# A change to a kernel

A Trainium2 kernel in Tile for eight cores. Each change is traced through the code before it is run; then its result is given, and at the end why.

## The inputs

From the reference program:

~~~python
kernel_name = 'mk_seq_preln_d1_jaxref_r4_fe9ed5'
_drawn_inputs = setup_float32
def setup_float32(seed: int=0):
    np.random.seed(seed)
    _w = jnp.asarray
    def _L0_attn_setup():
        import jax, jax.numpy as jnp
        import numpy as np
        MODEL_DIM = 256
        NUM_HEADS = 16
        HEAD_DIM = MODEL_DIM // NUM_HEADS
        WINDOW_SIZE = 64
        BATCH = 1
        SEQ_LEN = 1024
        def local_causal_bias(seq_len, window_size, dtype):
            i = jnp.arange(seq_len)[:, None]
            j = jnp.arange(seq_len)[None, :]
            allowed = (j <= i) & (j > i - window_size)
            neg_inf = jnp.array(-jnp.inf, dtype=dtype)
            return jnp.where(allowed, jnp.array(0.0, dtype=dtype), neg_inf)
        key = jax.random.key(0)
        k_h, k_q, k_k, k_v, k_o = jax.random.split(key, 5)
        s = 1.0 / np.sqrt(MODEL_DIM)
        hidden = jax.random.normal(k_h, (BATCH, SEQ_LEN, MODEL_DIM), dtype=jnp.float32)
        Wq = jax.random.normal(k_q, (MODEL_DIM, MODEL_DIM), dtype=jnp.float32) * s
        Wk = jax.random.normal(k_k, (MODEL_DIM, MODEL_DIM), dtype=jnp.float32) * s
        Wv = jax.random.normal(k_v, (MODEL_DIM, MODEL_DIM), dtype=jnp.float32) * s
        Wo = jax.random.normal(k_o, (MODEL_DIM, MODEL_DIM), dtype=jnp.float32) * s
        return {'hidden': hidden, 'Wq': Wq, 'Wk': Wk, 'Wv': Wv, 'Wo': Wo}
    _L0_attn_in = _L0_attn_setup()
    def _L0_ffn_setup():
        import jax, jax.numpy as jnp
        import numpy as np
        EPS = 1e-05
        def _quantize(W):
            gamma = jnp.mean(jnp.abs(W))
            return jnp.clip(jnp.round(W / (gamma + EPS)), -1.0, 1.0)
        key = jax.random.key(0)
        k_x, k_w1, k_b1, k_w2, k_b2 = jax.random.split(key, 5)
        n_embd = 256
        d_ff = 4 * n_embd
        B, S = (4, 1024)
        bound1 = 1.0 / np.sqrt(n_embd)
        bound2 = 1.0 / np.sqrt(d_ff)
        x = jax.random.normal(k_x, (B, S, n_embd), dtype=jnp.float32)
        W1 = jax.random.uniform(k_w1, (d_ff, n_embd), jnp.float32, -bound1, bound1)
        b1 = jax.random.uniform(k_b1, (d_ff,), jnp.float32, -bound1, bound1)
        W2 = jax.random.uniform(k_w2, (n_embd, d_ff), jnp.float32, -bound2, bound2)
        b2 = jax.random.uniform(k_b2, (n_embd,), jnp.float32, -bound2, bound2)
        return {'x': x, 'W1': W1, 'b1': b1, 'W2': W2, 'b2': b2}
    _L0_ffn_in = _L0_ffn_setup()
    _d = {'L0_attn_hidden': _L0_attn_in['hidden'], 'L0_attn_Wq': _L0_attn_in['Wq'], 'L0_attn_Wk': _L0_attn_in['Wk'], 'L0_attn_Wv': _L0_attn_in['Wv'], 'L0_attn_Wo': _L0_attn_in['Wo'], 'L0_ffn_W1': _L0_ffn_in['W1'], 'L0_ffn_b1': _L0_ffn_in['b1'], 'L0_ffn_W2': _L0_ffn_in['W2'], 'L0_ffn_b2': _L0_ffn_in['b2']}
    _x0 = _d['L0_attn_hidden']
    _d['L0_attn_hidden'] = jax.random.normal(jax.random.fold_in(jax.random.key(0), 1), (4, 2048, 256), dtype=_x0.dtype)
    del _x0
    return _d
def setup_float32(seed=0):
    import zlib
    import numpy as np
    out = dict(_drawn_inputs(seed))
    spreads = {}
    factors = {'L0_ffn_b1': 22.137, 'L0_ffn_b2': 64.0}
    for name, (base, spread) in spreads.items():
        noise = np.random.default_rng([zlib.crc32(name.encode()), seed]).standard_normal(out[name].shape)
        drawn = base * np.exp(spread * noise) if base else spread * noise
        out[name] = jnp.asarray(drawn.astype(out[name].dtype))
    for name, factor in factors.items():
        out[name] = (out[name] * factor).astype(out[name].dtype)
    return out
def setup_inputs():
    return {k: jnp.asarray(v).astype(jnp.bfloat16) for k, v in setup_float32(0).items()}
~~~

## The kernel

This version passes the check below.

~~~python
import numpy as np
import concourse.bass as bass
import concourse.tile as tile
from concourse import mybir
BF = mybir.dt.bfloat16
F32 = mybir.dt.float32
ALU = mybir.AluOpType
ACT = mybir.ActivationFunctionType
EPS = 1e-5
NEG = -1e30
def input_shard_spec():
    return {"L0_attn_hidden": (("core_a", "core_b"), None, None)}
def kernel(tc, ins, outs):
    nc = tc.nc
    hid = ins["L0_attn_hidden"]
    out = outs[0]
    V, S, G, T = nc.vector, nc.scalar, nc.gpsimd, nc.tensor
    i = np.arange(64)[:, None]
    j = np.arange(128)[None, :]
    ok = np.where(j < 64, j > i, (j - 64) <= i)
    ok0 = np.where(j < 64, False, (j - 64) <= i)
    mk = np.tile(np.where(ok, 0.0, NEG), (2, 1))
    mk0 = np.tile(np.where(ok0, 0.0, NEG), (2, 1))
    p = np.arange(128)[:, None]
    hm = ((p // 16) % 4 == np.arange(4)[None, :]).astype(np.float32)
    id64 = np.tile(np.eye(64), (2, 1))
    ident = np.eye(128, dtype=np.float32)
    consts = np.concatenate([ident, -ident, hm, id64, mk], axis=1).astype(np.float32)
    NCON = consts.shape[1]
    con_d = nc.inline_tensor(consts, name="own_consts")
    first_d = nc.inline_tensor(np.stack([mk0, mk]).astype(np.float32), name="own_first")
    pid = nc.sync.partition_id()
    h = pid % 2
    with tc.sbuf_pool(name="w", bufs=1) as wp, tc.sbuf_pool(name="wk", bufs=3) as wk, \
            tc.psum_pool(name="ps", bufs=2) as pp:
        con32 = wp.tile([128, NCON], F32, name="con32")
        S.dma_start(out=con32[:], in_=con_d[:, :])
        xa = wp.tile([128, 8, 256], BF, name="xa")
        xh = wp.tile([64, 256], BF, name="xh")
        fm32 = wp.tile([128, 128], F32, name="fm32")
        nc.sync.dma_start(out=xh[:], in_=hid[0, bass.ds(h * 960, 64), :])
        for c in range(4):
            nc.sync.dma_start(out=xa[:, 2 * c:2 * c + 2, :],
                              in_=hid[0, bass.ds(h * 1024 + c * 256, 256), :].rearrange("(p i) d -> p i d", p=128))
            if c == 0:
                nc.sync.dma_start(out=fm32[:], in_=first_d[bass.ds(h, 1), :, :].rearrange("o p i -> p (o i)"))
        wn = {}
        for nm in ("Wk", "Wq", "Wv", "Wo"):
            wn[nm] = wp.tile([128, 2, 256], BF, name="n" + nm)
            S.dma_start(out=wn[nm][:], in_=ins["L0_attn_" + nm].rearrange("(t p) d -> p t d", p=128))
        w1n = wp.tile([128, 8, 256], BF, name="w1n")
        S.dma_start(out=w1n[:], in_=ins["L0_ffn_W1"].rearrange("(t p) d -> p t d", p=128))
        w2n = wp.tile([128, 2, 1024], BF, name="w2n")
        S.dma_start(out=w2n[:], in_=ins["L0_ffn_W2"].rearrange("(t p) d -> p t d", p=128))
        b1r = wp.tile([8, 128], BF, name="b1r")
        S.dma_start(out=b1r[:], in_=ins["L0_ffn_b1"].rearrange("(t p) -> t p", p=128))
        b2r = wp.tile([128, 256], BF, name="b2r")
        S.dma_start(out=b2r[:], in_=ins["L0_ffn_b2"].rearrange("(o p) -> o p", o=1).broadcast_to([128, 256]))
        con = wp.tile([128, NCON], BF, name="con")
        V.tensor_copy(out=con[:], in_=con32[:])
        idt, nidt = con[:, 0:128], con[:, 128:256]
        hmask = con32[:, 256:260]
        id64t = con[:, 260:324]
        mkt = con[:, 324:452]
        mk0t = wp.tile([128, 128], BF, name="mk0t")
        G.tensor_copy(out=mk0t[:], in_=fm32[:])
        ones32 = wp.tile([128, 128], F32, name="ones32")
        G.memset(ones32[:], 1.0)
        ones1c = wp.tile([128, 1], BF, name="ones1c")
        G.memset(ones1c[:], 1.0)
        mhalf = wp.tile([128, 4], F32, name="mhalf")
        G.memset(mhalf[:], -0.5)
        def mmtile(shape, dt=F32, nm="mm"):
            return pp.tile(shape, dt, tag="mm", bufs=2, name=nm)
        def cp(eng, o, i_):
            if eng is S:
                S.copy(out=o, in_=i_)
            else:
                eng.tensor_copy(out=o, in_=i_)
        wT = {}
        def wprep(nm, eng):
            wT[nm] = wp.tile([128, 2, 256], BF, name="T" + nm)
            ps = mmtile([128, 2, 256], BF)
            for dt in range(2):
                for et in range(2):
                    if nm == "Wo":
                        src = wop[:, et, dt, :]
                    else:
                        src = wn[nm][:, et, dt * 128:(dt + 1) * 128]
                    T.transpose(ps[:, dt, et * 128:(et + 1) * 128], src, idt)
            cp(eng, wT[nm][:], ps[:])
        def ln_stats(tiles, mv, n, rstd):
            for k, t in enumerate(tiles):
                st = wk.tile([128, 6], F32, name="st")
                V.bn_stats(out=st[:n], in_=t)
                V.bn_aggr(out=mv[:n, k, :], in_=st[:n])
            k = len(tiles)
            G.tensor_scalar(out=rstd[:n, 0:k], in0=mv[:n, 0:k, 1], scalar1=EPS, scalar2=None, op0=ALU.add)
            G.tensor_tensor(out=rstd[:n, 0:k], in0=rstd[:n, 0:k], in1=mhalf[:n, 0:k], op=ALU.pow)
        xT = wp.tile([128, 2, 1088], BF, name="xT")
        def ln1(tiles, n, col0):
            k_ = len(tiles)
            mv = wk.tile([128, 2, 2], F32, name="mv")
            rstd = wk.tile([128, 2], F32, name="rstd")
            ln_stats(tiles, mv, n, rstd)
            ps = mmtile([128, 2, 256], BF)
            for k, t in enumerate(tiles):
                xn = wk.tile([128, 256], BF, name="xn")
                V.tensor_scalar(out=xn[:n], in0=t, scalar1=mv[:n, k, 0:1], scalar2=rstd[:n, k:k + 1],
                                op0=ALU.subtract, op1=ALU.mult)
                for dt in range(2):
                    T.transpose(ps[:, dt, k * 128:k * 128 + n], xn[:n, dt * 128:(dt + 1) * 128], idt[:n, :n])
            w = (k_ - 1) * 128 + n
            if k_ == 1:
                cp(V, xT[:, :, col0:col0 + w], ps[:, :, :w])
            else:
                cp(S, xT[:, :, col0:col0 + w].rearrange("d t (p k) -> d t p k", k=2),
                   ps[:].rearrange("d t (k p) -> d t p k", k=2))
        q4 = wp.tile([128, 2, 4, 1024], BF, name="q4")
        kT = wp.tile([128, 2, 1088], BF, name="kT")
        vw = wp.tile([128, 8, 2, 8, 33], BF, name="vw")
        G.memset(vw[:, :, 0, :, 32:33], 1.0)
        vh = wp.tile([64, 9, 8, 33], BF, name="vh")
        G.memset(vh[:, :, :, 32:33], 1.0)
        def kproj(c0, n):
            ps = mmtile([128, 2, 256])
            for et in range(2):
                for dt in range(2):
                    T.matmul(ps[:, et, :n], wT["Wk"][:, dt, et * 128:(et + 1) * 128], xT[:, dt, c0:c0 + n],
                             start=dt == 0, stop=dt == 1)
            cp(S, kT[:, :, c0:c0 + n], ps[:, :, :n])
        def qproj(c0, n):
            ps = mmtile([128, 2, 256])
            for et in range(2):
                for dt in range(2):
                    T.matmul(ps[:, et, :n], wT["Wq"][:, dt, et * 128:(et + 1) * 128], xT[:, dt, 64 + c0:64 + c0 + n],
                             start=dt == 0, stop=dt == 1)
            qT = wk.tile([128, 2, 256], BF, name="qT")
            cp(S, qT[:], ps[:])
            for hh in range(4):
                V.tensor_scalar(out=q4[:, :, hh, c0:c0 + n], in0=qT[:],
                                                   scalar1=hmask[:, hh:hh + 1], scalar2=None, op0=ALU.mult)
        def vproj(s0, n):
            ps = mmtile([128, 2, 8, 32])
            for u in range(n):
                for dt in range(2):
                    T.matmul(ps[:, u], xT[:, dt, 128 * (s0 + u):128 * (s0 + u) + 128], wT["Wv"][:, dt, :],
                             start=dt == 0, stop=dt == 1)
            cp(S, vw[:, s0:s0 + n, 0, :, 0:32], ps[:, :n])
        def vhalf(s0):
            ps = mmtile([64, 8, 32])
            for dt in range(2):
                T.matmul(ps[:], xT[:, dt, 128 * s0:128 * s0 + 64], wT["Wv"][:, dt, :], start=dt == 0, stop=dt == 1)
            cp(S, vh[:, s0, :, 0:32], ps[:])
        def vshift(s0, n):
            nc.sync.dma_start(out=vw[0:64, s0:s0 + n, 1, :, :], in_=vw[64:128, s0:s0 + n, 0, :, :])
            if n > 1:
                nc.sync.dma_start(out=vw[64:128, s0:s0 + n - 1, 1, :, :], in_=vw[0:64, s0 + 1:s0 + n, 0, :, :])
            nc.sync.dma_start(out=vw[64:128, s0 + n - 1, 1, :, :], in_=vh[:, s0 + n, :, :])
        ss = wp.tile([128, 2], F32, name="ss")
        thr = wp.tile([128, 2], F32, name="thr")
        nthr = wp.tile([128, 2], F32, name="nthr")
        wa = wp.tile([128, 2, 2048], BF, name="wa")
        wb = wp.tile([128, 2, 2048], BF, name="wb")
        w1T = wp.tile([128, 2, 1024], BF, name="w1T")
        w2T = wp.tile([128, 8, 256], BF, name="w2T")
        b1T = wp.tile([128, 8], F32, name="b1T")
        def ffn_quant():
            for k, w in ((0, w1n), (1, w2n)):
                V.tensor_scalar(out=wa[:, k, :].bitcast(mybir.dt.uint16),
                                in0=w[:].rearrange("p t d -> p (t d)").bitcast(mybir.dt.uint16),
                                scalar1=0x7FFF, scalar2=None, op0=ALU.bitwise_and)
            ps = mmtile([128, 2])
            for k in range(2):
                for jj in range(16):
                    T.matmul(ps[:, k:k + 1], wa[:, k, jj * 128:(jj + 1) * 128], ones1c[:], start=jj == 0, stop=jj == 15)
            V.tensor_copy(out=ss[:], in_=ps[:])
            ps = mmtile([128, 2])
            T.matmul(ps[:], ones32[:], ss[:], start=True, stop=True)
            V.tensor_scalar(out=thr[:], in0=ps[:], scalar1=0.5 / 262144.0, scalar2=0.5 * EPS, op0=ALU.mult, op1=ALU.add)
            V.tensor_scalar(out=nthr[:], in0=thr[:], scalar1=-1.0, scalar2=None, op0=ALU.mult)
            for k, w in ((0, w1n), (1, w2n)):
                wf = w[:].rearrange("p t d -> p (t d)")
                V.tensor_scalar(out=wa[:, k, :], in0=wf, scalar1=thr[:, k:k + 1], scalar2=None, op0=ALU.is_gt)
                V.tensor_scalar(out=wb[:, k, :], in0=wf, scalar1=nthr[:, k:k + 1], scalar2=None, op0=ALU.is_lt)
        def ffn_wt():
            for dt in range(2):
                for g in range(2):
                    ps = mmtile([128, 512])
                    for jj in range(4):
                        o = (g * 4 + jj) * 256 + dt * 128
                        T.matmul(ps[:, jj * 128:(jj + 1) * 128], wa[:, 0, o:o + 128], idt, start=True, stop=False)
                        T.matmul(ps[:, jj * 128:(jj + 1) * 128], wb[:, 0, o:o + 128], nidt, start=False, stop=True)
                    cp(S, w1T[:, dt, g * 512:(g + 1) * 512], ps[:])
            for g in range(4):
                ps = mmtile([128, 512])
                for jj in range(4):
                    ft, dh = g * 2 + jj // 2, jj % 2
                    o = dh * 1024 + ft * 128
                    T.matmul(ps[:, jj * 128:(jj + 1) * 128], wa[:, 1, o:o + 128], idt, start=True, stop=False)
                    T.matmul(ps[:, jj * 128:(jj + 1) * 128], wb[:, 1, o:o + 128], nidt, start=False, stop=True)
                cp(S, w2T[:, 2 * g:2 * g + 2, :].rearrange("f t d -> f (t d)"), ps[:])
            ps = mmtile([128, 8], BF)
            T.transpose(ps[:], b1r[:], idt[:8, :8])
            V.tensor_copy(out=b1T[:], in_=ps[:])
        rl = wp.tile([128, 16, 8], F32, name="rl")
        aT = wp.tile([128, 2, 1024], BF, name="aT")
        def attn(t):
            pst = mmtile([128, 2, 2, 64], BF, nm="aTps")
            pv = pp.tile([128, 2, 512], F32, tag="pv", bufs=1, name="pv")
            pvv = pv[:, :, 0:264].rearrange("q b (r c) -> q b r c", c=33)
            for b in (2 * t, 2 * t + 1):
                sc = pp.tile([128, 2, 2, 4, 64], F32, tag="sc", bufs=2, name="sc")
                m = mk0t if b == 0 else mkt
                for r in range(2):
                    rs = slice(64 * r, 64 * r + 64)
                    T.matmul(sc[:, r].rearrange("k e h q -> k (e h) q"), m[rs, :],
                             id64t[rs, :].unsqueeze(1).broadcast_to([64, 8, 64]), start=True, stop=False)
                for et in range(2):
                    for r in range(2):
                        rs = slice(64 * r, 64 * r + 64)
                        T.matmul(sc[:, r, et], kT[rs, et, 64 * b:64 * b + 128], q4[rs, et, :, 64 * b:64 * b + 64],
                                 start=False, stop=et == 1)
                P = wk.tile([128, 16, 64], BF, name="P")
                S.activation(out=P[:].rearrange("k h q -> k (h q)"), in_=sc[:].rearrange("k r e h q -> k (r e h q)"),
                             func=ACT.Exp, scale=0.25)
                for pr in range(8):
                    hd = 2 * pr
                    sl = ((hd // 4) % 2) * 8 + (hd // 8) * 4 + hd % 4
                    T.matmul(pvv[:, b % 2, pr, :], P[:, sl:sl + 2, :].rearrange("k h q -> k (h q)"),
                             vw[:, b // 2, b % 2, pr, :], start=True, stop=True)
            V.reciprocal(out=rl[:, 2 * t:2 * t + 2, :], in_=pvv[:, :, :, 32])
            a = wk.tile([128, 2, 8, 16], BF, name="a")
            for u in range(2):
                rs = slice(64 * u, 64 * u + 64)
                V.tensor_tensor(out=a[rs], in0=pvv[rs, :, :, 16 * u:16 * u + 16],
                                in1=rl[rs, 2 * t:2 * t + 2, :].unsqueeze(3).broadcast_to([64, 2, 8, 16]), op=ALU.mult)
            for b in range(2):
                T.transpose(pst[:, b].rearrange("e u q -> e (u q)"), a[:, b].rearrange("q r k -> q (r k)"), idt)
            cp(V, aT[:, :, 128 * t:128 * t + 128].rearrange("e u (b q) -> e b u q", b=2), pst[:])
        x1 = wp.tile([128, 8, 256], F32, name="x1")
        x2T = wp.tile([128, 2, 1024], BF, name="x2T")
        def post(t):
            ps = mmtile([128, 256])
            for u in range(2):
                T.matmul(ps[:], aT[:, u, 256 * (t // 2) + t % 2:256 * (t // 2) + t % 2 + 255:2], wT["Wo"][:, u, :], start=u == 0, stop=u == 1)
            V.tensor_tensor(out=x1[:, t, :], in0=ps[:], in1=xa[:, t, :], op=ALU.add)
            mv = wk.tile([128, 1, 2], F32, name="mv2")
            rstd = wk.tile([128, 1], F32, name="rstd2")
            ln_stats([x1[:, t, :]], mv, 128, rstd)
            xn = wk.tile([128, 256], BF, name="xn2")
            V.tensor_scalar(out=xn[:], in0=x1[:, t, :], scalar1=mv[:, 0, 0:1], scalar2=rstd[:, 0:1],
                            op0=ALU.subtract, op1=ALU.mult)
            G.tensor_tensor(out=x1[:, t, :], in0=x1[:, t, :], in1=b2r[:], op=ALU.add)
            ps = mmtile([128, 2, 128], BF)
            for dt in range(2):
                T.transpose(ps[:, dt, :], xn[:, dt * 128:(dt + 1) * 128], idt)
            cp(V, x2T[:, :, t * 128:(t + 1) * 128], ps[:])
        def ffn(t0, nt, yt):
            n = nt * 128
            hT = wk.tile([128, 8, 512], BF, name="hT", bufs=2)
            for ft in range(8):
                ps = mmtile([128, 512])
                for dt in range(2):
                    T.matmul(ps[:, :n], w1T[:, dt, ft * 128:(ft + 1) * 128], x2T[:, dt, t0 * 128:t0 * 128 + n],
                             start=dt == 0, stop=dt == 1)
                if ft % 2:
                    S.activation(out=hT[:, ft, :n], in_=ps[:, :n], func=ACT.Relu, bias=b1T[:, ft:ft + 1])
                else:
                    V.tensor_scalar(out=hT[:, ft, :n], in0=ps[:, :n], scalar1=b1T[:, ft:ft + 1], scalar2=0.0,
                                    op0=ALU.add, op1=ALU.max)
            for k in range(nt):
                ps = mmtile([128, 256])
                for ft in range(8):
                    T.matmul(ps[:], hT[:, ft, k * 128:(k + 1) * 128], w2T[:, ft, :], start=ft == 0, stop=ft == 7)
                V.tensor_tensor(out=yt[:, k, :], in0=ps[:], in1=x1[:, t0 + k, :], op=ALU.add)
        def send(t0, nt):
            yt = wp.tile([128, nt, 256], BF, name=f"y{t0}")
            ffn(t0, nt, yt)
            every = wp.tile([128, 8, nt * 256], BF, name=f"every{t0}")
            with tc.collective(replica_groups=[list(range(8))], shared_outs=[every[:]], sems=1) as cc:
                (recv,) = cc.sems
                inc = cc.remote_dma_broadcast_einops(every[:], yt[:].rearrange("p i d -> p (i d)"), remote_sem=recv,
                                                     repeat="R p f -> S p R f")
                cc.wait_inc(recv, inc, acquire=[every[:]])
            outr = out.rearrange("b s d -> (b s) d").rearrange("(r c p i) d -> c p r (i d)", r=8, c=4, i=2)
            for cc_ in range(nt // 2):
                nc.sync.dma_start(out=outr[t0 // 2 + cc_], in_=every[:, :, cc_ * 512:(cc_ + 1) * 512])
        wop = wp.tile([128, 2, 2, 128], BF, name="wop")
        wprep("Wk", S)
        wprep("Wq", S)
        wprep("Wv", S)
        def stageA(c):
            if c == 0:
                ln1([xh[:]], 64, 0)
            ln1([xa[:, 2 * c + k, :] for k in range(2)], 128, 64 + 256 * c)
            if c == 0:
                kproj(0, 64)
            kproj(64 + 256 * c, 256)
            qproj(256 * c, 256)
            vproj(2 * c, 2)
            vhalf(2 * c + 2)
            vshift(2 * c, 2)
        stageA(0)
        attn(0)
        stageA(1)
        attn(1)
        ffn_quant()
        for et in range(2):
            for a_ in range(2):
                G.tensor_copy(out=wop[:, et, a_, :].rearrange("e (r k) -> e r k", k=16),
                              in_=wn["Wo"][:, et, :].rearrange("e (r a k) -> e r a k", a=2, k=16)[:, :, a_, :])
        wprep("Wo", S)
        stageA(2)
        attn(2)
        post(0)
        post(1)
        ffn_wt()
        attn(3)
        post(2)
        post(3)
        stageA(3)
        attn(4)
        send(0, 4)
        attn(5)
        post(4)
        post(5)
        attn(6)
        send(4, 2)
        attn(7)
        post(6)
        post(7)
        send(6, 2)
~~~

## The check

Each version is built for the chip and then run in the instruction-level simulator with its race detector on. The run must end, and the outputs must be finite and agree with the reference within bounds. A version can fail by a data race, a semaphore race, a deadlock, NaN or inf, wrong values, a read of memory that it has not written, or a refusal by the build. The simulator fills memory that was never written with NaN and refuses most reads of bytes that still belong to an earlier tile. Tile gives a tile its slot at its first write; tiles of one tag take their slots in the order in which the code first writes them, while other ready work may be reordered; a deadlock over slots is found when the kernel is built.

## Change 1, to the kernel above

~~~diff
--- before.py
+++ after.py
@@ -1,3 +1,4 @@
+import ml_dtypes
 import numpy as np
 import concourse.bass as bass
 import concourse.tile as tile
@@ -9,7 +10,7 @@
 EPS = 1e-5
 NEG = -1e30
 def input_shard_spec():
-    return {"L0_attn_hidden": (("core_a", "core_b"), None, None)}
+    return {}
 def kernel(tc, ins, outs):
     nc = tc.nc
     hid = ins["L0_attn_hidden"]
@@ -27,51 +28,56 @@
     ident = np.eye(128, dtype=np.float32)
     consts = np.concatenate([ident, -ident, hm, id64, mk], axis=1).astype(np.float32)
     NCON = consts.shape[1]
-    con_d = nc.inline_tensor(consts, name="own_consts")
-    first_d = nc.inline_tensor(np.stack([mk0, mk]).astype(np.float32), name="own_first")
+    con_d = nc.inline_tensor(consts.astype(ml_dtypes.bfloat16), name="own_consts")
+    first_d = nc.inline_tensor(np.stack([mk0, mk]).astype(ml_dtypes.bfloat16), name="own_first")
     pid = nc.sync.partition_id()
     h = pid % 2
     with tc.sbuf_pool(name="w", bufs=1) as wp, tc.sbuf_pool(name="wk", bufs=3) as wk, \
             tc.psum_pool(name="ps", bufs=2) as pp:
-        con32 = wp.tile([128, NCON], F32, name="con32")
-        S.dma_start(out=con32[:], in_=con_d[:, :])
+        S.preload_act_table_set("natural_log_exp_and_others")
+        hidf = hid.rearrange("b s d -> (b s) d")
+        con = wp.tile([128, NCON], BF, name="con")
+        S.dma_start(out=con[:], in_=con_d[:, :])
         xa = wp.tile([128, 8, 256], BF, name="xa")
         xh = wp.tile([64, 256], BF, name="xh")
-        fm32 = wp.tile([128, 128], F32, name="fm32")
-        nc.sync.dma_start(out=xh[:], in_=hid[0, bass.ds(h * 960, 64), :])
-        for c in range(4):
-            nc.sync.dma_start(out=xa[:, 2 * c:2 * c + 2, :],
-                              in_=hid[0, bass.ds(h * 1024 + c * 256, 256), :].rearrange("(p i) d -> p i d", p=128))
-            if c == 0:
-                nc.sync.dma_start(out=fm32[:], in_=first_d[bass.ds(h, 1), :, :].rearrange("o p i -> p (o i)"))
+        mk0t = wp.tile([128, 128], BF, name="mk0t")
+        nc.sync.dma_start(out=xa[:, 0:2, :], in_=hidf[bass.ds(pid * 1024, 256), :].rearrange("(p i) d -> p i d", p=128))
+        nc.sync.dma_start(out=xh[:], in_=hidf[bass.ds((pid // 2) * 2048 + h * 960, 64), :])
+        nc.sync.dma_start(out=mk0t[:], in_=first_d[bass.ds(h, 1), :, :].rearrange("o p i -> p (o i)"))
         wn = {}
         for nm in ("Wk", "Wq", "Wv", "Wo"):
             wn[nm] = wp.tile([128, 2, 256], BF, name="n" + nm)
-            S.dma_start(out=wn[nm][:], in_=ins["L0_attn_" + nm].rearrange("(t p) d -> p t d", p=128))
+            if nm != "Wo":
+                S.dma_start(out=wn[nm][:], in_=ins["L0_attn_" + nm].rearrange("(t p) d -> p t d", p=128))
+        nc.sync.dma_start(out=xa[:, 2:8, :].rearrange("p (c i) d -> p c (i d)", i=2),
+                          in_=hidf[bass.ds(pid * 1024 + 256, 768), :].rearrange("(c p i) d -> p c (i d)", p=128, i=2))
         w1n = wp.tile([128, 8, 256], BF, name="w1n")
-        S.dma_start(out=w1n[:], in_=ins["L0_ffn_W1"].rearrange("(t p) d -> p t d", p=128))
         w2n = wp.tile([128, 2, 1024], BF, name="w2n")
-        S.dma_start(out=w2n[:], in_=ins["L0_ffn_W2"].rearrange("(t p) d -> p t d", p=128))
         b1r = wp.tile([8, 128], BF, name="b1r")
-        S.dma_start(out=b1r[:], in_=ins["L0_ffn_b1"].rearrange("(t p) -> t p", p=128))
         b2r = wp.tile([128, 256], BF, name="b2r")
-        S.dma_start(out=b2r[:], in_=ins["L0_ffn_b2"].rearrange("(o p) -> o p", o=1).broadcast_to([128, 256]))
-        con = wp.tile([128, NCON], BF, name="con")
-        V.tensor_copy(out=con[:], in_=con32[:])
-        idt, nidt = con[:, 0:128], con[:, 128:256]
-        hmask = con32[:, 256:260]
-        id64t = con[:, 260:324]
-        mkt = con[:, 324:452]
-        mk0t = wp.tile([128, 128], BF, name="mk0t")
-        G.tensor_copy(out=mk0t[:], in_=fm32[:])
+        nc.sync.dma_start(out=wn["Wo"][:], in_=ins["L0_attn_Wo"].rearrange("(t p) d -> p t d", p=128))
+        nc.sync.dma_start(out=w1n[:], in_=ins["L0_ffn_W1"].rearrange("(t p) d -> p t d", p=128))
+        nc.sync.dma_start(out=w2n[:], in_=ins["L0_ffn_W2"].rearrange("(t p) d -> p t d", p=128))
+        nc.sync.dma_start(out=b1r[:], in_=ins["L0_ffn_b1"].rearrange("(t p) -> t p", p=128))
+        nc.sync.dma_start(out=b2r[:], in_=ins["L0_ffn_b2"].rearrange("(o p) -> o p", o=1).broadcast_to([128, 256]))
+        mhalf = wp.tile([128, 4], F32, name="mhalf")
+        G.memset(mhalf[:], -0.5)
+        warm = wp.tile([128, 4], F32, name="warm")
+        G.tensor_tensor(out=warm[:], in0=mhalf[:], in1=mhalf[:], op=ALU.mult)
+        G.tensor_tensor(out=warm[:], in0=warm[:], in1=mhalf[:], op=ALU.pow)
+        epst = wp.tile([128, 1], F32, name="epst")
+        V.memset(epst[:], EPS)
         ones32 = wp.tile([128, 128], F32, name="ones32")
         G.memset(ones32[:], 1.0)
         ones1c = wp.tile([128, 1], BF, name="ones1c")
         G.memset(ones1c[:], 1.0)
-        mhalf = wp.tile([128, 4], F32, name="mhalf")
-        G.memset(mhalf[:], -0.5)
+        idt, nidt = con[:, 0:128], con[:, 128:256]
+        hmask = wp.tile([128, 4], F32, name="hmask")
+        V.tensor_copy(out=hmask[:], in_=con[:, 256:260])
+        id64t = con[:, 260:324]
+        mkt = con[:, 324:452]
         def mmtile(shape, dt=F32, nm="mm"):
-            return pp.tile(shape, dt, tag="mm", bufs=2, name=nm)
+            return pp.tile(shape, dt, tag="mm", bufs=3, name=nm)
         def cp(eng, o, i_):
             if eng is S:
                 S.copy(out=o, in_=i_)
@@ -84,17 +90,21 @@
             for dt in range(2):
                 for et in range(2):
                     if nm == "Wo":
-                        src = wop[:, et, dt, :]
+                        src = wn["Wo"][:, et, :].rearrange("e (r a k) -> e a r k", a=2, k=16)[:, dt]
                     else:
                         src = wn[nm][:, et, dt * 128:(dt + 1) * 128]
                     T.transpose(ps[:, dt, et * 128:(et + 1) * 128], src, idt)
             cp(eng, wT[nm][:], ps[:])
-        def ln_stats(tiles, mv, n, rstd):
+        def ln_stats(tiles, mv, n, rstd, fast=False):
             for k, t in enumerate(tiles):
                 st = wk.tile([128, 6], F32, name="st")
                 V.bn_stats(out=st[:n], in_=t)
                 V.bn_aggr(out=mv[:n, k, :], in_=st[:n])
             k = len(tiles)
+            if fast:
+                S.activation(out=rstd[:n, 0:k], in_=mv[:n, 0:k, 1], func=ACT.Ln, bias=epst[:n, 0:1])
+                S.activation(out=rstd[:n, 0:k], in_=rstd[:n, 0:k], func=ACT.Exp, scale=-0.5)
+                return
             G.tensor_scalar(out=rstd[:n, 0:k], in0=mv[:n, 0:k, 1], scalar1=EPS, scalar2=None, op0=ALU.add)
             G.tensor_tensor(out=rstd[:n, 0:k], in0=rstd[:n, 0:k], in1=mhalf[:n, 0:k], op=ALU.pow)
         xT = wp.tile([128, 2, 1088], BF, name="xT")
@@ -102,7 +112,7 @@
             k_ = len(tiles)
             mv = wk.tile([128, 2, 2], F32, name="mv")
             rstd = wk.tile([128, 2], F32, name="rstd")
-            ln_stats(tiles, mv, n, rstd)
+            ln_stats(tiles, mv, n, rstd, fast=col0 <= 64)
             ps = mmtile([128, 2, 256], BF)
             for k, t in enumerate(tiles):
                 xn = wk.tile([128, 256], BF, name="xn")
@@ -118,10 +128,8 @@
                    ps[:].rearrange("d t (k p) -> d t p k", k=2))
         q4 = wp.tile([128, 2, 4, 1024], BF, name="q4")
         kT = wp.tile([128, 2, 1088], BF, name="kT")
-        vw = wp.tile([128, 8, 2, 8, 33], BF, name="vw")
-        G.memset(vw[:, :, 0, :, 32:33], 1.0)
-        vh = wp.tile([64, 9, 8, 33], BF, name="vh")
-        G.memset(vh[:, :, :, 32:33], 1.0)
+        vw = wp.tile([128, 16, 8, 33], BF, name="vw")
+        G.memset(vw[:, :, :, 32:33], 1.0)
         def kproj(c0, n):
             ps = mmtile([128, 2, 256])
             for et in range(2):
@@ -140,23 +148,13 @@
             for hh in range(4):
                 V.tensor_scalar(out=q4[:, :, hh, c0:c0 + n], in0=qT[:],
                                                    scalar1=hmask[:, hh:hh + 1], scalar2=None, op0=ALU.mult)
-        def vproj(s0, n):
+        def vproj(b0, eng):
             ps = mmtile([128, 2, 8, 32])
-            for u in range(n):
-                for dt in range(2):
-                    T.matmul(ps[:, u], xT[:, dt, 128 * (s0 + u):128 * (s0 + u) + 128], wT["Wv"][:, dt, :],
+            for u in range(2):
+                for dt in range(2):
+                    T.matmul(ps[:, u], xT[:, dt, 64 * (b0 + u):64 * (b0 + u) + 128], wT["Wv"][:, dt, :],
                              start=dt == 0, stop=dt == 1)
-            cp(S, vw[:, s0:s0 + n, 0, :, 0:32], ps[:, :n])
-        def vhalf(s0):
-            ps = mmtile([64, 8, 32])
-            for dt in range(2):
-                T.matmul(ps[:], xT[:, dt, 128 * s0:128 * s0 + 64], wT["Wv"][:, dt, :], start=dt == 0, stop=dt == 1)
-            cp(S, vh[:, s0, :, 0:32], ps[:])
-        def vshift(s0, n):
-            nc.sync.dma_start(out=vw[0:64, s0:s0 + n, 1, :, :], in_=vw[64:128, s0:s0 + n, 0, :, :])
-            if n > 1:
-                nc.sync.dma_start(out=vw[64:128, s0:s0 + n - 1, 1, :, :], in_=vw[0:64, s0 + 1:s0 + n, 0, :, :])
-            nc.sync.dma_start(out=vw[64:128, s0 + n - 1, 1, :, :], in_=vh[:, s0 + n, :, :])
+            cp(eng, vw[:, b0:b0 + 2, :, 0:32], ps[:])
         ss = wp.tile([128, 2], F32, name="ss")
         thr = wp.tile([128, 2], F32, name="thr")
         nthr = wp.tile([128, 2], F32, name="nthr")
@@ -205,57 +203,61 @@
             V.tensor_copy(out=b1T[:], in_=ps[:])
         rl = wp.tile([128, 16, 8], F32, name="rl")
         aT = wp.tile([128, 2, 1024], BF, name="aT")
-        def attn(t):
-            pst = mmtile([128, 2, 2, 64], BF, nm="aTps")
-            pv = pp.tile([128, 2, 512], F32, tag="pv", bufs=1, name="pv")
-            pvv = pv[:, :, 0:264].rearrange("q b (r c) -> q b r c", c=33)
-            for b in (2 * t, 2 * t + 1):
-                sc = pp.tile([128, 2, 2, 4, 64], F32, tag="sc", bufs=2, name="sc")
-                m = mk0t if b == 0 else mkt
+        def attn(b):
+            m = mk0t if b == 0 else mkt
+            sc = [pp.tile([128, 2, 4, 64], F32, tag="sc", bufs=3, name="sc") for _ in range(2)]
+            for r in range(2):
+                rs = slice(64 * r, 64 * r + 64)
+                T.matmul(sc[r][:].rearrange("k e h q -> k (e h) q"), m[rs, :],
+                         id64t[rs, :].unsqueeze(1).broadcast_to([64, 8, 64]), start=True, stop=False)
+            for et in range(2):
                 for r in range(2):
                     rs = slice(64 * r, 64 * r + 64)
-                    T.matmul(sc[:, r].rearrange("k e h q -> k (e h) q"), m[rs, :],
-                             id64t[rs, :].unsqueeze(1).broadcast_to([64, 8, 64]), start=True, stop=False)
-                for et in range(2):
-                    for r in range(2):
-                        rs = slice(64 * r, 64 * r + 64)
-                        T.matmul(sc[:, r, et], kT[rs, et, 64 * b:64 * b + 128], q4[rs, et, :, 64 * b:64 * b + 64],
-                                 start=False, stop=et == 1)
-                P = wk.tile([128, 16, 64], BF, name="P")
-                S.activation(out=P[:].rearrange("k h q -> k (h q)"), in_=sc[:].rearrange("k r e h q -> k (r e h q)"),
-                             func=ACT.Exp, scale=0.25)
-                for pr in range(8):
-                    hd = 2 * pr
-                    sl = ((hd // 4) % 2) * 8 + (hd // 8) * 4 + hd % 4
-                    T.matmul(pvv[:, b % 2, pr, :], P[:, sl:sl + 2, :].rearrange("k h q -> k (h q)"),
-                             vw[:, b // 2, b % 2, pr, :], start=True, stop=True)
-            V.reciprocal(out=rl[:, 2 * t:2 * t + 2, :], in_=pvv[:, :, :, 32])
-            a = wk.tile([128, 2, 8, 16], BF, name="a")
+                    T.matmul(sc[r][:, et], kT[rs, et, 64 * b:64 * b + 128], q4[rs, et, :, 64 * b:64 * b + 64],
+                             start=False, stop=et == 1)
+            P = wk.tile([128, 16, 64], BF, name="P")
+            for r in range(2):
+                S.activation(out=P[:, 8 * r:8 * r + 8, :].rearrange("k h q -> k (h q)"),
+                             in_=sc[r][:].rearrange("k e h q -> k (e h q)"), func=ACT.Exp, scale=0.25)
+            pv = pp.tile([128, 512], F32, tag="pv", bufs=2, name="pv")
+            pvv = pv[:, 0:264].rearrange("q (r c) -> q r c", c=33)
+            pst = pv[:, 320:384].bitcast(BF)
+            for pr in range(8):
+                hd = 2 * pr
+                sl = ((hd // 4) % 2) * 8 + (hd // 8) * 4 + hd % 4
+                T.matmul(pvv[:, pr, :], P[:, sl:sl + 2, :].rearrange("k h q -> k (h q)"), vw[:, b, pr, :],
+                         start=True, stop=True)
+            V.reciprocal(out=rl[:, b, :], in_=pvv[:, :, 32])
+            a = wk.tile([128, 8, 16], BF, name="a")
             for u in range(2):
                 rs = slice(64 * u, 64 * u + 64)
-                V.tensor_tensor(out=a[rs], in0=pvv[rs, :, :, 16 * u:16 * u + 16],
-                                in1=rl[rs, 2 * t:2 * t + 2, :].unsqueeze(3).broadcast_to([64, 2, 8, 16]), op=ALU.mult)
-            for b in range(2):
-                T.transpose(pst[:, b].rearrange("e u q -> e (u q)"), a[:, b].rearrange("q r k -> q (r k)"), idt)
-            cp(V, aT[:, :, 128 * t:128 * t + 128].rearrange("e u (b q) -> e b u q", b=2), pst[:])
+                V.tensor_tensor(out=a[rs], in0=pvv[rs, :, 16 * u:16 * u + 16],
+                                in1=rl[rs, b, :].unsqueeze(2).broadcast_to([64, 8, 16]), op=ALU.mult)
+            T.transpose(pst, a[:].rearrange("q r k -> q (r k)"), idt)
+            cp(V, aT[:, :, 64 * b:64 * b + 64], pst.rearrange("e (u q) -> e u q", u=2))
         x1 = wp.tile([128, 8, 256], F32, name="x1")
         x2T = wp.tile([128, 2, 1024], BF, name="x2T")
-        def post(t):
-            ps = mmtile([128, 256])
-            for u in range(2):
-                T.matmul(ps[:], aT[:, u, 256 * (t // 2) + t % 2:256 * (t // 2) + t % 2 + 255:2], wT["Wo"][:, u, :], start=u == 0, stop=u == 1)
-            V.tensor_tensor(out=x1[:, t, :], in0=ps[:], in1=xa[:, t, :], op=ALU.add)
-            mv = wk.tile([128, 1, 2], F32, name="mv2")
-            rstd = wk.tile([128, 1], F32, name="rstd2")
-            ln_stats([x1[:, t, :]], mv, 128, rstd)
-            xn = wk.tile([128, 256], BF, name="xn2")
-            V.tensor_scalar(out=xn[:], in0=x1[:, t, :], scalar1=mv[:, 0, 0:1], scalar2=rstd[:, 0:1],
-                            op0=ALU.subtract, op1=ALU.mult)
-            G.tensor_tensor(out=x1[:, t, :], in0=x1[:, t, :], in1=b2r[:], op=ALU.add)
-            ps = mmtile([128, 2, 128], BF)
-            for dt in range(2):
-                T.transpose(ps[:, dt, :], xn[:, dt * 128:(dt + 1) * 128], idt)
-            cp(V, x2T[:, :, t * 128:(t + 1) * 128], ps[:])
+        def post(c):
+            t = 2 * c
+            ps = mmtile([128, 2, 256])
+            for i_ in range(2):
+                for u in range(2):
+                    T.matmul(ps[:, i_], aT[:, u, 256 * c + i_:256 * c + i_ + 255:2], wT["Wo"][:, u, :],
+                             start=u == 0, stop=u == 1)
+            V.tensor_tensor(out=x1[:, t:t + 2, :], in0=ps[:], in1=xa[:, t:t + 2, :], op=ALU.add)
+            mv = wk.tile([128, 2, 2], F32, name="mv2")
+            rstd = wk.tile([128, 2], F32, name="rstd2")
+            ln_stats([x1[:, t + i_, :] for i_ in range(2)], mv, 128, rstd, fast=c == 3)
+            ps = mmtile([128, 2, 2, 128], BF)
+            for i_ in range(2):
+                xn = wk.tile([128, 256], BF, name="xn2")
+                V.tensor_scalar(out=xn[:], in0=x1[:, t + i_, :], scalar1=mv[:, i_, 0:1], scalar2=rstd[:, i_:i_ + 1],
+                                op0=ALU.subtract, op1=ALU.mult)
+                for dt in range(2):
+                    T.transpose(ps[:, dt, i_, :], xn[:, dt * 128:(dt + 1) * 128], idt)
+            cp(V, x2T[:, :, t * 128:(t + 2) * 128].rearrange("d e (i q) -> d e i q", i=2), ps[:])
+            for i_ in range(2):
+                G.tensor_tensor(out=x1[:, t + i_, :], in0=x1[:, t + i_, :], in1=b2r[:], op=ALU.add)
         def ffn(t0, nt, yt):
             n = nt * 128
             hT = wk.tile([128, 8, 512], BF, name="hT", bufs=2)
@@ -269,11 +271,13 @@
                 else:
                     V.tensor_scalar(out=hT[:, ft, :n], in0=ps[:, :n], scalar1=b1T[:, ft:ft + 1], scalar2=0.0,
                                     op0=ALU.add, op1=ALU.max)
-            for k in range(nt):
-                ps = mmtile([128, 256])
-                for ft in range(8):
-                    T.matmul(ps[:], hT[:, ft, k * 128:(k + 1) * 128], w2T[:, ft, :], start=ft == 0, stop=ft == 7)
-                V.tensor_tensor(out=yt[:, k, :], in0=ps[:], in1=x1[:, t0 + k, :], op=ALU.add)
+            for k in range(0, nt, 2):
+                ps = mmtile([128, 2, 256])
+                for i_ in range(2):
+                    for ft in range(8):
+                        T.matmul(ps[:, i_], hT[:, ft, (k + i_) * 128:(k + i_ + 1) * 128], w2T[:, ft, :],
+                                 start=ft == 0, stop=ft == 7)
+                V.tensor_tensor(out=yt[:, k:k + 2, :], in0=ps[:], in1=x1[:, t0 + k:t0 + k + 2, :], op=ALU.add)
         def send(t0, nt):
             yt = wp.tile([128, nt, 256], BF, name=f"y{t0}")
             ffn(t0, nt, yt)
@@ -286,10 +290,6 @@
             outr = out.rearrange("b s d -> (b s) d").rearrange("(r c p i) d -> c p r (i d)", r=8, c=4, i=2)
             for cc_ in range(nt // 2):
                 nc.sync.dma_start(out=outr[t0 // 2 + cc_], in_=every[:, :, cc_ * 512:(cc_ + 1) * 512])
-        wop = wp.tile([128, 2, 2, 128], BF, name="wop")
-        wprep("Wk", S)
-        wprep("Wq", S)
-        wprep("Wv", S)
         def stageA(c):
             if c == 0:
                 ln1([xh[:]], 64, 0)
@@ -298,36 +298,32 @@
                 kproj(0, 64)
             kproj(64 + 256 * c, 256)
             qproj(256 * c, 256)
-            vproj(2 * c, 2)
-            vhalf(2 * c + 2)
-            vshift(2 * c, 2)
+            vproj(4 * c, S)
+            vproj(4 * c + 2, S)
+        wprep("Wk", S)
+        wprep("Wq", V)
+        wprep("Wv", S)
         stageA(0)
         attn(0)
+        attn(1)
         stageA(1)
-        attn(1)
+        attn(2)
+        attn(3)
+        wprep("Wo", S)
+        post(0)
+        for b in range(4, 8):
+            attn(b)
         ffn_quant()
-        for et in range(2):
-            for a_ in range(2):
-                G.tensor_copy(out=wop[:, et, a_, :].rearrange("e (r k) -> e r k", k=16),
-                              in_=wn["Wo"][:, et, :].rearrange("e (r a k) -> e r a k", a=2, k=16)[:, :, a_, :])
-        wprep("Wo", S)
+        ffn_wt()
+        post(1)
         stageA(2)
-        attn(2)
-        post(0)
-        post(1)
-        ffn_wt()
-        attn(3)
+        for b in range(8, 12):
+            attn(b)
         post(2)
+        stageA(3)
+        send(0, 4)
+        for b in range(12, 16):
+            attn(b)
         post(3)
-        stageA(3)
-        attn(4)
-        send(0, 4)
-        attn(5)
-        post(4)
-        post(5)
-        attn(6)
         send(4, 2)
-        attn(7)
-        post(6)
-        post(7)
         send(6, 2)
~~~

### Trace

**Step 1. The diff in order.**
- `input_shard_spec` returns `{}`, so `hid` becomes the full [4, 2048, 256] tensor on each core.
- The constants become bf16. `con` and `mk0t` are loaded directly, and `con32` and `fm32` disappear.
- The `xa`, `xh`, Wo, W1, W2, b1 and b2 loads move or change queue.
- New tiles are `warm`, `epst` and `hmask`. There is also an activation-table preload.
- Tag `mm` goes to 3 buffers. `sc` becomes one bank with 3 buffers, and `pv` one bank with 2.
- `wprep("Wo")` reads a strided view, and `wop` goes.
- `ln_stats` gains a `fast` branch.
- `vw` becomes [128, 16, 8, 33]. `vhalf`, `vshift` and `vh` go.
- `attn` works on one 64-row block. `post` works on a pair of tiles, and the second half of `ffn` on pairs.
- The call schedule is new.

**Step 2. Input rows.** `hidf[bass.ds(pid * 1024, 256), :]` for pid 7 starts at 7168. The second load starts at 7424 for 768 rows and ends at 8192, which is the tensor's end. The halo start is `(pid // 2) * 2048 + h * 960`: pid 0 gives 0, pid 3 gives 3008 and pid 7 gives 7104, ending at 7168. Core 7's own rows start at 7168, so the halo is the 64 rows before them. For even pid the halo is real but unrelated data, masked by `mk0`. `xa[:, 2:8]` viewed as [128, 3, 512] matches source "(c p i) d -> p c (i d)", so slot 2c+i holds row 256c+2p+i, as before.

**Step 3. Constants.** Is bf16 enough? The identity, its negative, `hm` and `id64` hold 0, 1 and -1. NEG = -1e30 lies in bf16's exponent range. `hmask` is now a float32 copy of `con[:, 256:260]`, written before `qproj`. The names `idt`, `nidt`, `id64t`, `mkt` and `mk0t` all have a writer above their first use.

**Step 4. PSUM space.** A `mm` tile is at most [128, 2, 256] float32 = 2048 bytes, so 3 banks. `sc` is [128, 2, 4, 64] float32 = 2048 bytes, 3 banks. `pv` is 512 float32 = 2048 bytes, 2 banks. The total is 8 banks of 8.

**Step 5. Slots.** Could the `sc` pairs lock? Block 0 writes s0 and s1. Block 1 writes s2, then s3, which needs s0. s0 is released after block 0's first Exp, which needs only s0's own three matmuls. No reader of s0 depends on s3. For `pv`, block 2 needs block 0's last copy into `aT`, which depends on nothing later. `mm` tiles are each drained by one instruction before anything that produces a later tile is needed; the old `pst` of tag `mm` is gone. The `wk` tags have three slots, and no call holds more than two of one tag. No cycle appears.

**Step 6. Accumulation in `sc`.** The mask matmul for r covers all 512 columns with `start=True`, then et 0 and 1 add 256 columns each with `start=False`. Only one `start` occurs per bank. The two row tiles (partitions 0-63 and 64-127) write different tiles, hence different banks while both are live, and s3 gets s0's bank only after s0 is released, which avoids the row-tile hazard that the Trainium skill's PSUM page describes. P receives slots 8r..8r+7 in order e, h; `sl` for pr=3 is hd=6: 8+0+2=10, that is r=1, e=0, h=2, the same layout as before.

**Step 7. `pst` inside the `pv` bank.** `pvv` uses columns 0 to 263, and `pst` columns 320 to 383 seen as 128 bf16. Could the transpose damage `pvv`? The PSUM page says a 2-byte transpose clears the bank's bits, not data. Every `pvv` product is a single `start=True, stop=True` matmul, so nothing is still accumulating. The transpose reads `a`, whose two producers read `pvv`, and `a` also depends on `reciprocal`; so VectorE's reads end before TensorE writes that bank. The later copy of `pst` waits for the transpose. Byte offset 1280 is word-aligned and the run even, so each pair fills one word. The slice is contiguous, so the bitcast has a definite [128, 128] shape.

**Step 8. Value blocks.** `vproj(b0)` multiplies xT columns 64(b0+u) to +128. After `stageA(0)` xT holds 320 columns; block 3 reads 192 to 319. After `stageA(3)` block 15 reads 960 to 1087, the last of 1088. Each `vw[:, b]` thus holds exactly the 128 keys that `kT[..., 64*b:64*b+128]` covers. This replaces both shift DMAs, and no wait remained for them. The memset fills column 32 for all 16 blocks, the copies columns 0 to 31, so all 33 are written.

**Step 9. Output of attention.** `rl[:, b, :]` is [128, 8]; `pvv[rs, :, 16u:16u+16]` and the broadcast are [64, 8, 16]. The result transposes to [(r k), (u q)] and lands at `aT[:, u, 64b + q]`. `post(0)` reads columns 0, 2, ..., 254 and 1, 3, ..., 255; `post(3)` with i_=1 starts at 769, stop 1024, 128 items. All four blocks precede each `post`: 0-3, 4-7, 8-11, 12-15.

**Step 10. `wprep("Wo")`.** The source is now `wn["Wo"][:, et, :].rearrange("e (r a k) -> e a r k", a=2, k=16)[:, dt]`, a [128, 8, 16] view with steps 32 and 1. The order of elements equals the removed `wop[:, et, a, :]`. Is the operand legal? Dim 0 steps one partition and two free dims follow, inside the 4-D layout in the SBUF page. The output is [128, 128], equal in count. Whether the builder's transpose insists on a two-dim input does not follow from the printed lines; the printed matmuls accept outputs whose dims differ from their moving operand, such as `ps[:, u]` in `vproj`. This remains the least certain new operand, with no printed rule against it.

**Step 11. The fast statistics.** `Ln` with bias `epst` then `Exp` with scale -0.5 gives (var+eps)^-0.5. `epst` is memset first. The ScalarE page puts Ln and Exp together in the preloaded set, and errors of a few hundred ULP are far below bf16 rounding. `fast` holds for col0 0 and 64 and for `post(3)`. The in-place second activation depends on the first, and Tile orders it. `warm` computes 0.25^-0.5 = 2 from written data and is never read.

**Step 12. `post` and `ffn`.** Two groups share one `mm` bank, but i_=0 finishes both u before i_=1 starts; the later clear leaves data alone. `x1` gets b2 only after both `xn` reads in code order. The `x2T` copy has [128, 2, 2, 128] on both sides. In `ffn`, `nt` is 4 or 2, so k pairs are complete, and adds take one PSUM input and one SBUF input. `send(0, 4)` follows `post(1)` and `ffn_wt`; `send(4, 2)` and `send(6, 2)` follow `post(2)` and `post(3)`. The collective code and its waits are untouched.

**Step 13. Weighing.** No race, cycle, unwritten read or wrong index was found. The riskiest new access by memory is `pst` sharing a bank with `pvv`, closed by `T.transpose(pst, a[:]...)` depending on `a`. The residual doubt is a builder refusal of the three-dim transpose source, or of an unseen interface such as `preload_act_table_set`. The forecast is a pass.

Verdict before the run: it passes the check (chance of passing: 77 in 100).

### Result

The version was refused by the build.

~~~text
AssertionError: matmul: the stationary operand (lhsT) lowers to [[512, 128], [32, 8], [1, 16]], which must be a [K, M] pattern with exactly one free dimension (got 3 dims including the partition dim); slice or rearrange lhsT so its free dims merge (the compiler back end: "RHS AP can only have one free dimension")
~~~

## Trying a fix

The message says that a matmul's stationary operand lowers to [[512, 128], [32, 8], [1, 16]] where one free dimension is required. In wprep("Wo") the new src views wn["Wo"] as "e (r a k) -> e a r k" and takes [:, dt]. A row of that tile is 2*256 = 512 elements; r has 8 values at step a*k = 32, k has 16 at step 1. Since 16 differs from 32, the two free dims cannot merge. T.transpose passes src as lhsT. Step 10 raised this as a doubt but did not settle it. Removing wop set the fault off. A repair that keeps this transpose has to supply the same 128 columns as one free dimension. A slice cannot do that, and permuting the transpose's output would not separate the partitions by a, so the packed copy returns. The other stationary operands, including a[:], P and the stepped aT slice, merge to one free dimension.

~~~diff
--- before.py
+++ after.py
@@ -91,5 +91,5 @@
                 for et in range(2):
                     if nm == "Wo":
-                        src = wn["Wo"][:, et, :].rearrange("e (r a k) -> e a r k", a=2, k=16)[:, dt]
+                        src = wop[:, et, dt, :]
                     else:
                         src = wn[nm][:, et, dt * 128:(dt + 1) * 128]
@@ -310,4 +310,9 @@
         attn(2)
         attn(3)
+        wop = wp.tile([128, 2, 2, 128], BF, name="wop")
+        for et in range(2):
+            for a_ in range(2):
+                G.tensor_copy(out=wop[:, et, a_, :].rearrange("e (r k) -> e r k", k=16),
+                              in_=wn["Wo"][:, et, :].rearrange("e (r a k) -> e r a k", a=2, k=16)[:, :, a_, :])
         wprep("Wo", S)
         post(0)
~~~

Each wop[:, et, dt, :] is 128 adjacent elements, so lhsT has one free dimension, and the four copies write all of wop before its transposes read it. The tile adds 1024 bytes per partition to roughly 165 KiB, within the 208 KiB usable. No PSUM tile or slot changes. The remaining risk is a fault that this refusal hid in the later calls, post, ffn or send, or in the run, such as the shared pv bank; a pass is likely. Chance of passing: 83 in 100.

The patched version passed the check.

The build's refusal is gone and the check passes, in the simulator and not on a chip. The patch cures the fault for the check: each transpose reads a contiguous run of 128. It gives up the removal of `wop`, at the price of four GpSimd copies and 1024 bytes per partition. The forecast's "roughly 165 KiB" recounts to about 161. Placing the columns in packed order already at the `wn["Wo"]` load is another possible repair, which was not tried.

## Why change 1 failed

The rule comes from the builder's message: a matmul's stationary operand may have exactly one free dimension, and in a transpose the data itself is that operand. Before the change, `wop` protected these lines: the scattered view was only the input of `G.tensor_copy`, where several free dims are accepted, and TensorE read one contiguous run.

On a chip. The build refuses this version, so no program exists and nothing reaches a chip.

The trace in hindsight. Step 10 reached the right line and let it go. It derived the deciding pattern, then judged it legal by the general 4-D layout of the SBUF page. That layout says what an access pattern can encode; it does not say what a matmul's stationary operand may be. Its second support, that outputs "such as `ps[:, u]`" differ in dims from their moving operand, concerns the output and the moving side, while a transpose's source is the stationary side.

Two printed facts pointed the other way. The passing code spent four `G.tensor_copy` calls on `wop`, whose only reader was this transpose. And every other stationary operand is sliced or merged to one free dim, while only moving operands and outputs carry more.

Step 13 still named a builder refusal of this source as part of its residual doubt, but forecast a pass. Two slips decided nothing: step 8 speaks of "both shift DMAs" where `vshift` issued three, and step 5 gives the `wk` tags three slots where `hT` has `bufs=2`. The bank count of step 4, the slot order and the row ranges hold, and the patched version passed with all of them unchanged.

To carry over. When a change drops a staging copy and hands a rearranged view straight to a transpose or as a matmul's stationary operand, write out its free steps and counts: that stationary side must merge into one free dimension, and a multi-dim moving operand or output elsewhere is no evidence for it.
